# Pacing of the first three expert weight loads on the sync engine's DMA queue

A Trainium2 kernel in raw Bass, reviewed for correctness before it was run.

## The reference

~~~python
import numpy as np
import jax
import jax.numpy as jnp
def _softmax(x, axis=-1):
    return jax.nn.softmax(x, axis=axis)
def _gelu(x):
    return jax.nn.gelu(x, approximate=True)
def _silu(x):
    return jax.nn.silu(x)
def _sigmoid(x):
    return jax.nn.sigmoid(x)
def _layernorm(x, axis=-1, eps=1e-05):
    m = jnp.mean(x, axis=axis, keepdims=True)
    v = jnp.var(x, axis=axis, keepdims=True)
    return (x - m) / jnp.sqrt(v + eps)
def _scatter_add(tgt, idx, src, axis=0):
    return tgt.at[idx].add(src)
def _segment_sum(src, seg, n):
    return jax.ops.segment_sum(src, seg, n)
kernel_name = 'mk_vit_tower_cls_d1_tok_img1024_r4_459782'
def setup_inputs(seed: int=0):
    np.random.seed(seed)
    _w = jnp.asarray
    def _rec_inputs():
        import jax
        import jax.numpy as jnp
        _rk = jax.random.key(seed)
        x = -0.00016672 + 0.999947 * jax.random.normal(jax.random.fold_in(_rk, 1), (16, 96, 96, 3), jnp.float32)
        cls_tok = 0.02 * jax.random.normal(jax.random.fold_in(_rk, 5), (1, 1, 256), jnp.float32)
        return (x, cls_tok)
    x, cls_tok = _rec_inputs()
    def _L0_tok_setup():
        import jax, jax.numpy as jnp
        import numpy as np
        P = 16
        E = 256
        def patchify(images, patch_size):
            B, H, W, C = images.shape
            hp, wp = (H // patch_size, W // patch_size)
            x = images.reshape(B, hp, patch_size, wp, patch_size, C)
            x = x.transpose(0, 1, 3, 2, 4, 5)
            return x.reshape(B, hp * wp, patch_size * patch_size * C)
        key = jax.random.key(seed)
        k_img, k_w, k_b, k_pos = jax.random.split(key, 4)
        B, H, W, C = (64, 96, 96, 3)
        patch_dim = P * P * C
        patch_count = H // P * (W // P)
        images = jax.random.normal(k_img, (B, H, W, C), dtype=jnp.float32)
        W_proj = jax.random.normal(k_w, (E, patch_dim), dtype=jnp.float32) * patch_dim ** (-0.5)
        b_proj = jax.random.normal(k_b, (E,), dtype=jnp.float32) * 0.02
        pos_emb = jax.random.normal(k_pos, (patch_count, E), dtype=jnp.float32) * 0.02
        return {'images': images, 'W_proj': W_proj, 'b_proj': b_proj, 'pos_emb': pos_emb}
    _L0_tok_all = _L0_tok_setup()
    _L0_tok_in = {k: v for k, v in _L0_tok_all.items() if k in ('W_proj', 'b_proj', 'pos_emb')}
    del _L0_tok_all
    def _L0_attn_setup():
        import jax, jax.numpy as jnp
        import numpy as np
        B, T, C = (2, 512, 256)
        H = 16
        D = C // H
        key = jax.random.key(seed)
        k1, k2, k3, k4, k5 = jax.random.split(key, 5)
        s = 0.02
        return {'x': jax.random.normal(k1, (B, T, C), dtype=jnp.float32), 'W_qkv': jax.random.normal(k2, (C, 3 * C), dtype=jnp.float32) * s, 'b_qkv': jnp.zeros((3 * C,), dtype=jnp.float32), 'W_out': jax.random.normal(k3, (C, C), dtype=jnp.float32) * s, 'b_out': jnp.zeros((C,), dtype=jnp.float32)}
    _L0_attn_all = _L0_attn_setup()
    _L0_attn_in = {k: v for k, v in _L0_attn_all.items() if k in ('W_qkv', 'b_qkv', 'W_out', 'b_out')}
    del _L0_attn_all
    def _L0_ffn_setup():
        import jax, jax.numpy as jnp
        import numpy as np
        E, D, F, GATE_DIM = (8, 256, 1024, 16)
        B, T = (2, 512)
        key = jax.random.key(seed)
        ks = jax.random.split(key, 7)
        s = 0.02
        return {'hidden_states': jax.random.normal(ks[0], (B, T, D), dtype=jnp.float32), 'w_red': jax.random.normal(ks[1], (D, GATE_DIM), dtype=jnp.float32) * s, 'wg': jax.random.normal(ks[2], (E, GATE_DIM), dtype=jnp.float32), 'w1': jax.random.normal(ks[3], (E, D, F), dtype=jnp.float32) * s, 'b1': jax.random.normal(ks[4], (E, F), dtype=jnp.float32) * s, 'w2': jax.random.normal(ks[5], (E, F, D), dtype=jnp.float32) * s, 'b2': jax.random.normal(ks[6], (E, D), dtype=jnp.float32) * s}
    _L0_ffn_all = _L0_ffn_setup()
    _L0_ffn_in = {k: v for k, v in _L0_ffn_all.items() if k in ('w_red', 'wg', 'w1', 'b1', 'w2', 'b2')}
    del _L0_ffn_all
    return {'x': x, 'cls_tok': cls_tok, 'L0_tok_W_proj': _L0_tok_in['W_proj'], 'L0_tok_b_proj': _L0_tok_in['b_proj'], 'L0_tok_pos_emb': _L0_tok_in['pos_emb'], 'L0_attn_W_qkv': _L0_attn_in['W_qkv'], 'L0_attn_b_qkv': _L0_attn_in['b_qkv'], 'L0_attn_W_out': _L0_attn_in['W_out'], 'L0_attn_b_out': _L0_attn_in['b_out'], 'L0_ffn_w_red': _L0_ffn_in['w_red'], 'L0_ffn_wg': _L0_ffn_in['wg'], 'L0_ffn_w1': _L0_ffn_in['w1'], 'L0_ffn_b1': _L0_ffn_in['b1'], 'L0_ffn_w2': _L0_ffn_in['w2'], 'L0_ffn_b2': _L0_ffn_in['b2']}
def reference(x, cls_tok, L0_tok_W_proj, L0_tok_b_proj, L0_tok_pos_emb, L0_attn_W_qkv, L0_attn_b_qkv, L0_attn_W_out, L0_attn_b_out, L0_ffn_w_red, L0_ffn_wg, L0_ffn_w1, L0_ffn_b1, L0_ffn_w2, L0_ffn_b2):
    import jax
    import jax.numpy as jnp
    def _L0_tok_ref(images, W_proj, b_proj, pos_emb):
        import jax, jax.numpy as jnp
        import numpy as np
        P = 16
        E = 256
        def patchify(images, patch_size):
            B, H, W, C = images.shape
            hp, wp = (H // patch_size, W // patch_size)
            x = images.reshape(B, hp, patch_size, wp, patch_size, C)
            x = x.transpose(0, 1, 3, 2, 4, 5)
            return x.reshape(B, hp * wp, patch_size * patch_size * C)
        patches = patchify(images, P)
        out = jnp.einsum('bnd,ed->bne', patches, W_proj) + b_proj + pos_emb[None, :, :]
        return out
    def _L0_attn_ref(x, W_qkv, b_qkv, W_out, b_out):
        import jax, jax.numpy as jnp
        import numpy as np
        B, T, C = (2, 512, 256)
        H = 16
        D = C // H
        Bx, Tx, Cx = x.shape
        qkv = x @ W_qkv + b_qkv
        q, k, v = jnp.split(qkv, 3, axis=-1)
        def heads(t):
            return t.reshape(Bx, Tx, H, D).transpose(0, 2, 1, 3)
        q, k, v = (heads(q), heads(k), heads(v))
        att = jnp.einsum('bhtd,bhsd->bhts', q, k) / np.sqrt(D).astype(np.float32)
        causal = jnp.tril(jnp.ones((Tx, Tx), dtype=bool))
        att = jnp.where(causal[None, None], att, -jnp.inf)
        att = jax.nn.softmax(att, axis=-1)
        out = jnp.einsum('bhts,bhsd->bhtd', att, v)
        out = out.transpose(0, 2, 1, 3).reshape(Bx, Tx, Cx)
        return out @ W_out + b_out
    def _L0_ffn_ref(hidden_states, w_red, wg, w1, b1, w2, b2):
        import jax, jax.numpy as jnp
        import numpy as np
        E, D, F, GATE_DIM = (8, 256, 1024, 16)
        B, T = (2, 512)
        b, t, c = hidden_states.shape
        x = hidden_states.reshape(-1, c)
        red = x @ w_red
        wg_n = wg / jnp.maximum(jnp.linalg.norm(wg, axis=1, keepdims=True), 0.0001)
        logits = red @ wg_n.T
        gates = jax.nn.softmax(logits, axis=1)
        idx = jnp.argmax(gates, axis=1)
        scores = jnp.take_along_axis(gates, idx[:, None], axis=1)
        h = jax.nn.gelu(jnp.einsum('td,edf->etf', x, w1) + b1[:, None, :], approximate=False)
        y = jnp.einsum('etf,efd->etd', h, w2) + b2[:, None, :]
        out = jnp.take_along_axis(y, idx[None, :, None], axis=0)[0]
        out = out * scores
        return out.reshape(b, t, c)
    h = _L0_tok_ref(x, L0_tok_W_proj, L0_tok_b_proj, L0_tok_pos_emb)
    h = jnp.concatenate([jnp.broadcast_to(cls_tok, (h.shape[0], 1, h.shape[2])), h], axis=1)
    h = h + _L0_attn_ref(_layernorm(h, axis=-1), L0_attn_W_qkv, L0_attn_b_qkv, L0_attn_W_out, L0_attn_b_out)
    h = h + _L0_ffn_ref(_layernorm(h, axis=-1), L0_ffn_w_red, L0_ffn_wg, L0_ffn_w1, L0_ffn_b1, L0_ffn_w2, L0_ffn_b2)
    return h
_drawn_inputs = setup_inputs
def setup_inputs(seed=0):
    import zlib
    import numpy as np
    out = dict(_drawn_inputs(seed))
    spreads = {'L0_attn_b_qkv': (0.0, 0.1), 'L0_attn_b_out': (0.0, 0.1)}
    factors = {'cls_tok': 2.821,
     'L0_tok_b_proj': 2.733,
     'L0_tok_pos_emb': 2.832,
     'L0_ffn_w_red': 2.805,
     'L0_ffn_wg': 2.794,
     'L0_ffn_w1': 2.737,
     'L0_ffn_b1': 8.0,
     'L0_ffn_b2': 8.0}
    for name, (base, spread) in spreads.items():
        noise = np.random.default_rng([zlib.crc32(name.encode()), seed]).standard_normal(out[name].shape)
        drawn = base * np.exp(spread * noise) if base else spread * noise
        out[name] = jnp.asarray(drawn.astype(out[name].dtype))
    for name, factor in factors.items():
        out[name] = (out[name] * factor).astype(out[name].dtype)
    return out
~~~

## The kernel before

This version passed the check below.

Parts that the change does not touch are left out, as marked.

~~~python
from contextlib import ExitStack
import numpy as np
import concourse.bass as bass
from concourse import mybir
ALU = mybir.AluOpType
ACT = mybir.ActivationFunctionType
F32 = mybir.dt.float32
BF16 = mybir.dt.bfloat16
U32 = mybir.dt.uint32
I32 = mybir.dt.int32
AX = mybir.AxisListType
B, PATCHES, D, HEADS, DH = 16, 36, 256, 16, 16
S = PATCHES + 1
T = B * S
P = 128
NT = -(-T // P)
TP = NT * P
TAIL = T - (NT - 1) * P
PD = 768
KE = PD // P
KD = D // P
HH = HEADS // KD
HS = HH * S
PAIRS = B // 2
ROW_B = 64
ROWS = ROW_B + S
HQ = HEADS // 4
QS = HQ * S
ALLS = HEADS * S
GH = 3
CH = -(-HEADS // GH)
GS = GH * S
VW = DH + 1
VI = HEADS * VW
HALF = T // 2
HALF_T = -(-HALF // P)
E, F = 8, 1024
FT = F // P
OVF = (T + E * (P - 1)) // P - E
RING = 4
EPS = 1e-5
WARM = 6
NOROW = 1024
APART = 1024
BY_PE = 3
EARLY = 3
ROW = 2 * D + 128
ONCHIP = 2
_F = {}
# ... lines 50 to 55 left out
NF = _at
_B = {}
# ... lines 58 to 61 left out
NB = _at
PROJ_AT = {-(-min(P * (j + 1), T) // (2 * S)) - 1 + 3: j for j in range(NT)}
STEPS = max(PROJ_AT) + 1
LAST = PAIRS - 1
SPLIT = ((0, 32), (32, S))
VALUES_AT = (0, 1, 2, 2, 6)
DV = D + E
def constants():
# ... lines 70 to 89 left out
    def putb(name, v):
        a, b = _B[name]
        cb[:, a:b] = v
    putb("seat", (p[:, None] < S) & (p[:, None] == np.arange(ROWS)[None] % ROW_B))
    causal = np.where((np.arange(S)[None] <= p[:, None]) | (p[:, None] >= S), 0.0, -1e30)
    putb("causal", np.tile(causal, (1, HH)))
    putb("ones", 1.0)
    putb("before", p[:, None] < p[None])
    putb("base", np.tile(APART // P * (1 + np.arange(E)), NT)[None])
    slot = np.arange(ONCHIP * P)
    iota = (APART * (1 + slot // P) + slot % P).astype(np.float32).reshape(1, ONCHIP * P)
    return cf, cb.astype(np.dtype("bfloat16")), iota
def vit_tower(nc, embed_in, places_in, b_proj, w_qkv, b_qk, b_v, w_out, w_out_t, b_out, b_out_c, wg, w_red_t, w1, b1, w2, b2,
              cf_d, cb_d, iota_d, out):
    ctx = ExitStack()
    with ctx:
        def sb(name, shape, dt=F32):
            return ctx.enter_context(nc.sbuf_tensor(name, shape, dt))
        def sem(name):
            return ctx.enter_context(nc.semaphore(name))
        slot_d = nc.dram_tensor("slot_scratch", [(E + 1) * APART, ROW], F32, kind="Internal").ap()
        of_expert = slot_d[APART:, :].rearrange("(e a) n -> a e n", a=APART)
        v_d = nc.dram_tensor("v_scratch", [TP, D], F32, kind="Internal").ap()
        cf = sb("cf", [P, NF])
        cb = sb("cb", [P, NB], BF16)
        def C(name):
            a, b = _F[name]
            return cf[:, a:b]
        def CB(name):
            a, b = _B[name]
            return cb[:, a:b]
        ident = C("ident")
        iota = sb("iota", [P, ONCHIP * P])
        pos = sb("pos", [P, NT, D])
        bproj = sb("bproj", [P, D])
        wqkv = sb("wqkv", [P, KD, 3 * D + E])
        wout = sb("wout", [P, KD, D + E])
        bqk = sb("bqk", [P, 2 * KD])
        bqs = sb("bqs", [P, KD])
        bkm = sb("bkm", [P, HQ])
        bv = sb("bv", [P, KD])
        bout = sb("bout", [P, D])
        b1s = sb("b1s", [P, E, FT])
        b1o = sb("b1o", [P, OVF, FT])
        b2s = sb("b2s", [P, E, D])
        b2o = sb("b2o", [P, OVF, D])
        wgs = sb("wgs", [E, 16])
        wgsq = sb("wgsq", [E, 16])
        wgn = sb("wgn", [E, 16])
        wgv = sb("wgv", [E, 4])
        wgnt = sb("wgnt", [16, E])
        wredt = sb("wredt", [16, D])
        wmean = sb("wmean", [16, 2])
        woutt = sb("woutt", [P, KD, D])
        boutc = sb("boutc", [P, KD])
        Gc = wqkv[:, :, 3 * D:3 * D + E]
        WG = wout[:, :, D:D + E]
        bo = sb("bo", [P, E])
        std = sb("std", [P, NT])
        early = sb("early", [P, KE * (TP + D)])
        emb = early[:, :].rearrange("p (k n) -> p k n", k=KE)
        vbd = sb("vbd", [GS, B * VI])
        h = sb("h", [P, NT, D + E])
        xnt = sb("xnt", [P, KD, TP])
        qt = sb("qt", [P, KD, TP])
        wide = sb("wide", [P, KD * B * QS])
        kbd = wide[:, :].rearrange("p (c b h s) -> p c b h s", c=KD, b=B, h=HQ)
        place32 = wide[:, 0:NT * ONCHIP * P].rearrange("p (j s) -> p j s", j=NT)
        probs = sb("probs", [ROWS, 2, CH * GS])
        probst = sb("probst", [GS, 2, CH * ROWS])
        negmax = sb("negmax", [ROWS, 2, HEADS])
        rsum = sb("rsum", [ROWS, 2, HEADS])
        o = sb("o", [ROWS, 2, D])
        ot = sb("ot", [P, KD, TP])
        stats = sb("stats", [P, NT, 6])
        mv = sb("mv", [P, NT, 2])
        veps = sb("veps", [P, NT])
        rstd = sb("rstd", [P, NT])
        stats2 = sb("stats2", [P, NT, 6])
        mv2 = sb("mv2", [P, NT, 2])
        veps2 = sb("veps2", [P, NT])
        rstd2 = sb("rstd2", [P, NT])
        shift2 = sb("shift2", [P, NT])
        hz = sb("hz", [P, NT, ROW])
        nil = sb("nil", [P, ROW])
        xn = hz[:, :, D:2 * D]
        hG = h[:, :, D:D + E]
        blank = nil[:, 0:D].bitcast(BF16)
        hz_id = hz[:, :, :].bitcast(U32)[:, :, 2 * D]
        hz_score = hz[:, :, 2 * D + 1]
        lg = sb("lg", [P, NT, E])
        lmax = sb("lmax", [P, NT])
        prio = sb("prio", [P, NT, E])
        best = sb("best", [P, NT])
        hotb = sb("hotb", [P, NT, E], BF16)
        low = sb("low", [P, NT, E])
        elow = sb("elow", [P, NT, E])
        esum = sb("esum", [P, NT])
        rtmp = sb("rtmp", [P, NT, E])
        key = sb("key", [P, NT])
        keyu = sb("keyu", [P, NT], U32)
        over = sb("over", [P, E, OVF])
        novf = sb("novf", [P, E])
        cnt = sb("cnt", [P, E])
        pre = sb("pre", [P, E, E])
        incl = sb("incl", [P, E])
        excl = sb("excl", [P, E])
        tcmp = sb("tcmp", [P, OVF, E])
        teid = sb("teid", [P, OVF])
        meta = sb("meta", [P, 2 * OVF + 1], I32)
        orow = sb("orow", [P, OVF])
        obase = sb("obase", [P, OVF])
        obefore = sb("obefore", [P, OVF, E])
        spare = sb("spare", [P, 1])
        at = [0]
        def late(n):
            at[0] += n
            return early[:, at[0] - n:at[0]]
        rows = late(RING * ROW).rearrange("p (r n) -> p r n", r=RING)
        more = wide[:, NT * ONCHIP * P:NT * ONCHIP * P + (E - RING) * ROW].rearrange("p (r n) -> p r n", r=E - RING)
        gt = late(2 * FT * P).rearrange("p (b f n) -> p b f n", b=2, f=FT)
        xt = late(2 * KD * P).rearrange("p (b k n) -> p b k n", b=2, k=KD)
        yout = pos[:, 0:2, :]
        hsum = sb("hsum", [P, 2, D])
        def row_of(t):
            r = t % E
            return rows[:, r, :] if r < RING else more[:, r - RING, :]
        w1s = sb("w1s", [P, RING, KD, F])
        w2s = sb("w2s", [P, RING, FT, D])
        vrow = hz[:, :, 0:D]
        v3 = [w[0:GS, RING - 1, :, :].rearrange("p a b -> p (a b)").rearrange("p (b d) -> p b d", d=D)
              for w in (w1s, w2s)]
        ps = ctx.enter_context(nc.psum_tensor("ps", [P, 8, 512], F32))
        BP, BO, BZ = 4, 6, 7
        QK_BANK = ((3, 4, 0, 1), (7, 6, 7, 7))
        BC, BIN, BX = 3, 0, ((6, 5), (BZ, 4))
        PROJ_BANK = (BZ, BZ, BZ, 1, 2)
        cum = ps[:, BC, 0:NT * E]
        cntp = ps[:, BIN, 240:240 + E]
        wg_ps = ps[:, 6, 16:16 + KD * E].rearrange("p (c e) -> p c e", e=E)
        bo_ps = ps[:, 6, 40:40 + E]
        xg = hz[:, :, D:DV]
        def o_bank(u):
            return BO if u < LAST - 1 else LAST - u
        names = """loaded_pos loaded_bproj loaded_iota pos_ready loaded_cf loaded_cb loaded_wqkv loaded_wout loaded_bqk
            loaded_bv loaded_bout loaded_b1 loaded_b2 loaded_wg loaded_wred
            embedded h_saved veps_ready rstd_ready xn_ready xnt_ps xnt_ready vrow_ps vrow_ready vrow_stored
            wg_sq wg_norm wgn_ready wgnt_ps wgnt_ready wred_ready g_ps bqs_ready
            qk_ps k0_ready k1_ready q0_ready q1_ready v_zeroed v_ready pads_ready blank_ready wg_ready
            scores_ps shifted_ready lg_ready probs_ready probst_ps probst_ready o_ps o_ready ot_ps ot_ready
            hb_ready proj_ps veps2_ready rstd2_ready shift2_ready h2_ready z_pool z_act
            loaded_woutt loaded_boutc gc_ready wg_ps hg_ready
            hot_ready keyu_ready esum_ready score_ready cum_ps place32_dve
            nil_ready slots_cleared ids_ready spread spill_cleared soon_ps soon0_ready soon1_ready count_ps count_ready hsum_ready
            xt_ps xt_ready hidden_ps gelu_ready y_ps y_ready
            meta_ready
            dve_chain""".split()
        q = {n: sem(n) for n in names}
        loaded_emb = [sem(f"loaded_emb{k}") for k in range(KE)]
        loaded_v = [sem(f"loaded_v{g}") for g in range(2)]
        loaded_w = [sem(f"loaded_w{r}") for r in range(RING)]
        scattered = [sem(f"scattered{b}") for b in range(2)]
        gathered = [sem(f"gathered{t}") for t in range(E)]
        block = ctx.enter_context(nc.Block())
        def tile_of(t):
            b1t = b1s[:, t, :] if t < E else b1o[:, t - E, :]
            b2t = b2s[:, t, :] if t < E else b2o[:, t - E, :]
            return t % RING, b1t, b2t
        @block.sync
        def _(sp):
            for k in range(KE):
                sp.dma_start(emb[:, k, :], embed_in[k]).then_inc(loaded_emb[k], 16)
            sp.dma_start(pos[:, :, :], places_in).then_inc(q["loaded_pos"], 16)
            sp.dma_start(wqkv[:, :, 0:3 * D], w_qkv.rearrange("(k p) n -> p k n", p=P)).then_inc(q["loaded_wqkv"], 16)
            sp.dma_start(cb[:, :], cb_d).then_inc(q["loaded_cb"], 16)
            sp.dma_start(wout[:, :, 0:D], w_out.rearrange("(k p) n -> p k n", p=P)).then_inc(q["loaded_wout"], 16)
            sp.dma_start(woutt[:, :, :], w_out_t.rearrange("(k p) n -> p k n", p=P)).then_inc(q["loaded_woutt"], 16)
            def load_expert(t):
                r = t % RING
                if t >= RING:
                    sp.wait_ge(q["y_ps"], t - RING + 1)
                sp.dma_start(w1s[:, r, :, :], w1[t].rearrange("(k p) f -> p k f", p=P)).then_inc(loaded_w[r], 16)
                sp.dma_start(w2s[:, r, :, :], w2[t].rearrange("(k p) d -> p k d", p=P)).then_inc(loaded_w[r], 16)
            sp.dma_start(bout[:, :], b_out.partition_broadcast(P)).then_inc(q["loaded_bout"], 16)
            sp.wait_ge(q["nil_ready"], 2)
            sp.dma_start(of_expert[0:P, :, :], nil[:, :].unsqueeze(1).to_broadcast([P, E, ROW]))\
              .then_inc(q["slots_cleared"], 16)
            for g, (j0, j1) in enumerate(((0, HALF_T), (HALF_T, NT))):
                sp.wait_ge(q["vrow_ready"], j1)
                sp.dma_start(v_d[j0 * P:j1 * P, :].rearrange("(j p) d -> p j d", p=P), vrow[:, j0:j1, :])\
                  .then_inc(q["vrow_stored"], 16)
                sp.wait_ge(q["vrow_stored"], 16 * (g + 1))
                of_half = v_d[g * HALF:(g + 1) * HALF, :].rearrange("(b s) d -> s b d", s=S)
                for r in range(GH):
                    for s0, s1 in SPLIT:
                        sp.dma_start(v3[g][r * S + s0:r * S + s1, :, :], of_half[s0:s1, :, :]).then_inc(loaded_v[g], 16)
            sp.dma_start(iota[:, :], iota_d.partition_broadcast(P).rearrange("p o n -> p (o n)"))\
              .then_inc(q["loaded_iota"], 16)
            sp.dma_start(b1s[:, :, :], b1).then_inc(q["loaded_b1"], 16)
            for t in range(RING - 1):
                load_expert(t)
            for e in range(0, E, 2):
                sp.dma_start(b2s[:, e:e + 2, :], b2[e:e + 2].partition_broadcast(P)).then_inc(q["loaded_b2"], 16)
            sp.wait_ge(q["v_ready"], PAIRS)
            load_expert(RING - 1)
            def load_rows(t):
                sp.dma_start(row_of(t), of_expert[0:P, t, :]).then_inc(gathered[t], 16)
            sp.wait_ge(q["spread"], 16 * NT)
            for t in (*range(ONCHIP, RING), *range(ONCHIP), *range(RING, E)):
                load_rows(t)
            for t in range(RING, E):
                load_expert(t)
            sp.wait_ge(q["meta_ready"], 1)
            n = sp.value_load(meta[0:1, 2 * OVF:2 * OVF + 1], min_val=0, max_val=OVF)
            with sp.If(n > 0):
                for t in range(E):
                    sp.wait_ge(gathered[t], 16)
                for i in range(OVF):
                    sp.dma_start(of_expert[(i + 1) * P:(i + 2) * P, :, :], nil[:, :].unsqueeze(1).to_broadcast([P, E, ROW]))\
                      .then_inc(q["spill_cleared"], 16)
                sp.wait_ge(q["spread"], 16 * 2 * NT)
            for i in range(OVF):
                with sp.If(n > i):
                    e = sp.value_load(meta[0:1, i:i + 1], min_val=0, max_val=E - 1)
                    row = sp.value_load(meta[0:1, OVF + i:OVF + i + 1], min_val=0, max_val=(E + 1) * APART - P)
                    r = (E + i) % RING
                    sp.wait_ge(q["y_ps"], E + i - RING + 1)
                    sp.dma_start(w1s[:, r, :, :],
                                 w1[bass.ds(e, 1)].rearrange("o (k p) f -> p (o k) f", p=P)).then_inc(loaded_w[r], 16)
                    sp.dma_start(w2s[:, r, :, :],
                                 w2[bass.ds(e, 1)].rearrange("o (k p) d -> p (o k) d", p=P)).then_inc(loaded_w[r], 16)
                    sp.dma_start(b1o[:, i, :],
                                 b1[:, bass.ds(e, 1), :].rearrange("p o f -> p (o f)")).then_inc(loaded_w[r], 16)
                    sp.dma_start(b2o[:, i, :], b2[bass.ds(e, 1)].partition_broadcast(P).rearrange("p o d -> p (o d)"))\
                      .then_inc(loaded_w[r], 16)
                    sp.wait_ge(scattered[i % 2], 16 * (i // 2 + 1))
                    sp.dma_start(row_of(E + i), slot_d[bass.ds(row, P), :]).then_inc(gathered[i], 16)
            for b in range(2):
                sp.wait_ge(scattered[b], 16 * E // 2)
        @block.scalar
        def _(act):
            act.dma_start(wgs[:, :], wg).then_inc(q["loaded_wg"], 16)
            act.dma_start(cf[:, :], cf_d).then_inc(q["loaded_cf"], 16)
            act.dma_start(wredt[:, :], w_red_t).then_inc(q["loaded_wred"], 16)
            act.dma_start(bproj[:, :], b_proj.partition_broadcast(P)).then_inc(q["loaded_bproj"], 16)
            act.dma_start(bqk[:, :], b_qk).then_inc(q["loaded_bqk"], 16)
            act.dma_start(bv[:, :], b_v).then_inc(q["loaded_bv"], 16)
            act.dma_start(boutc[:, :], b_out_c).then_inc(q["loaded_boutc"], 16)
            def save_turned(j):
                act.wait_ge(q["xnt_ps"], j + 1)
                nc.scalar.activation(xnt[:, :, j * P:(j + 1) * P],
                                     ps[:, 5 + 2 * (j % 2), 0:KD * P].rearrange("p (k n) -> p k n", k=KD),
                                     ACT.Copy).then_inc(q["xnt_ready"], 1)
            def save_values(j):
                act.wait_ge(q["vrow_ps"], j + 1)
                nc.scalar.activation(hz[:, j, 0:DV], ps[:, VALUES_AT[j], 0:DV], ACT.Copy).then_inc(q["vrow_ready"], 1)
            def second_rows(j):
                act.wait_ge(q["veps2_ready"], j + 1)
                nc.scalar.activation(hz[:, j, 0:D], ps[:, PROJ_BANK[j], 0:D], ACT.Copy)
                act.wait_ge(q["shift2_ready"], j - BY_PE + 1)
                nc.scalar.activation(hz[:, j, D:2 * D], ps[:, PROJ_BANK[j], 0:D], ACT.Identity,
                                     bias=shift2[:, j:j + 1], scale=rstd2[:, j:j + 1]).then_inc(q["z_act"], 1)
            def second_keys(a):
                act.wait_ge(q["qk_ps"], 4 * a + 2)
                for hd in range(HQ):
                    m = nc.scalar.activation(kbd[:, 1, a * B // 2:(a + 1) * B // 2, hd, :],
                                             ps[:, QK_BANK[a][1], 0:HALF].rearrange("p (b s) -> p b s", s=S),
                                             ACT.Identity, bias=bkm[:, hd:hd + 1], scale=C("kmask")[:, hd:hd + 1])
                m.then_inc(q["k1_ready"], 1)
            def second_queries(a):
                act.wait_ge(q["qk_ps"], 4 * a + 4)
                nc.scalar.activation(qt[:, 1, a * HALF:(a + 1) * HALF], ps[:, QK_BANK[a][3], 0:HALF],
                                     ACT.Identity, bias=bqs[:, 1:2], scale=DH ** -0.5).then_inc(q["q1_ready"], 1)
            def exponentials(u):
                act.wait_ge(q["shifted_ready"], u + 1)
                nc.scalar.activation(probs[:, u % 2, 0:ALLS], probs[:, u % 2, 0:ALLS], ACT.Exp).then_inc(q["probs_ready"], 1)
            save_turned(0)
            save_turned(1)
            save_values(0)
            save_turned(2)
            save_values(1)
            save_values(2)
            for j in range(HALF_T, NT):
                save_turned(j)
            act.wait_ge(q["bqs_ready"], 1)
            act.wait_ge(q["pads_ready"], 1)
            second_keys(0)
            second_queries(0)
            for j in range(HALF_T, NT):
                save_values(j)
            exponentials(0)
            second_keys(1)
            act.wait_ge(q["loaded_bv"], 16)
            def save_output(u):
                act.wait_ge(q["ot_ps"], u + 1)
                for c in range(KD):
                    src = ps[:, o_bank(u), VI + c * ROWS:VI + c * ROWS + 2 * ROW_B].rearrange("p (a s) -> p a s", a=2)[:, :, 0:S]
                    nc.scalar.activation(ot[:, c, u * 2 * S:(u + 1) * 2 * S].rearrange("p (a s) -> p a s", a=2),
                                         src, ACT.Identity, bias=bv[:, c:c + 1]).then_inc(q["ot_ready"], 1)
            def save_probs(u):
                if u >= 2:
                    act.wait_ge(q["o_ps"], u - 1)
                for half in range(2):
                    act.wait_ge(q["probst_ps"], 2 * u + half + 1)
                    nc.scalar.activation(probst[:, u % 2, half * GH * ROWS:(half + 1) * GH * ROWS],
                                         ps[0:GS, BP + half, 0:GH * ROWS], ACT.Copy).then_inc(q["probst_ready"], 1)
            def weigh(j):
                act.wait_ge(q["rstd2_ready"], j + 1)
                nc.scalar.activation(elow[:, j, :], low[:, j, :], ACT.Exp, scale=rstd2[:, j:j + 1],
                                     accum_out=esum[:, j:j + 1]).then_inc(q["esum_ready"], 1)
            for i in range(1, PAIRS):
                if i >= 3:
                    save_output(i - 3)
                save_probs(i - 1)
                exponentials(i)
                if i == 2:
                    second_queries(1)
            save_output(PAIRS - 3)
            save_probs(LAST)
            for u in range(PAIRS - 2, PAIRS):
                save_output(u)
            act.wait_ge(q["hot_ready"], 1)
            for j in range(EARLY):
                weigh(j)
            for j in range(BY_PE, NT):
                second_rows(j)
            for t in range(ONCHIP):
                act.wait_ge(q["soon_ps"], KD * t + 1)
                nc.scalar.activation(xt[:, t, 0, :], ps[:, BX[t][0], 0:P], ACT.Copy).then_inc(q["soon0_ready"], 1)
            act.wait_ge(q["hot_ready"], 2)
            for j in range(EARLY, NT):
                weigh(j)
            nc.scalar.activation(spare[:, :], low[:, 0, 0:1], ACT.Gelu)
            act.wait_ge(q["loaded_b1"], 16)
            def gelu(t):
                b1t = tile_of(t)[1]
                if t >= 2:
                    act.wait_ge(q["y_ps"], t - 1)
                for f in range(FT):
                    if f % 4 == 0:
                        act.wait_ge(q["hidden_ps"], 2 * t + f // 4 + 1)
                    nc.scalar.activation(gt[:, t % 2, f, :],
                                         ps[:, 2 * (t % 2) + f // 4, (f % 4) * P:(f % 4 + 1) * P],
                                         ACT.Gelu, bias=b1t[:, f:f + 1]).then_inc(q["gelu_ready"], 1)
            for t in range(E):
                gelu(t)
            act.wait_ge(q["meta_ready"], 1)
            n = act.value_load(meta[0:1, 2 * OVF:2 * OVF + 1], min_val=0, max_val=OVF)
            for i in range(OVF):
                with act.If(n > i):
                    act.wait_ge(loaded_w[i % RING], 32 * 2 + 64)
                    gelu(E + i)
        @block.tensor
        def _(pe):
            def embed(k, j):
                return nc.tensor.matmul(ps[:, j, 0:D], emb[:, k, j * P:(j + 1) * P], emb[:, k, TP:TP + D],
                                        start=(k == 0), stop=(k == KE - 1))
            pe.wait_ge(q["blank_ready"], 1)
            for _ in range(WARM):
                nc.tensor.matmul(ps[:, BZ, :], blank[:, 0:P], blank, start=True, stop=True)
            for k in range(KE - 3):
                pe.wait_ge(loaded_emb[k], 16)
                for j in range(NT):
                    embed(k, j)
                if k == 1:
                    pe.wait_ge(q["wgn_ready"], 1)
                    nc.tensor.transpose(ps[0:16, BZ, 0:E], wgn[:, :], ident[0:E, 0:E]).then_inc(q["wgnt_ps"], 1)
                if k == KE - 4:
                    pe.wait_ge(q["wgnt_ready"], 1)
                    pe.wait_ge(q["wred_ready"], 1)
                    for c in range(KD):
                        m = nc.tensor.matmul(ps[:, BZ, 16 + c * E:16 + (c + 1) * E], wredt[:, c * P:(c + 1) * P],
                                             wgnt[:, :], start=True, stop=True)
                    m.then_inc(q["g_ps"], 1)
            for k in range(KE - 3, KE):
                pe.wait_ge(loaded_emb[k], 16)
            for j in range(NT):
                for k in range(KE - 3, KE):
                    m = embed(k, j)
                m.then_inc(q["embedded"], 1)
                if j == NT - 2:
                    pe.wait_ge(q["gc_ready"], 1)
                    pe.wait_ge(q["loaded_woutt"], 16)
                    for c in range(KD):
                        for k in range(KD):
                            nc.tensor.matmul(wg_ps[:, c, :], woutt[:, k, c * P:(c + 1) * P], Gc[:, k, :],
                                             start=(k == 0), stop=(k == KD - 1))
                    pe.wait_ge(q["loaded_boutc"], 16)
                    for k in range(KD):
                        m = nc.tensor.matmul(bo_ps, boutc[:, k:k + 1].to_broadcast([P, P]), Gc[:, k, :],
                                             start=(k == 0), stop=(k == KD - 1))
                    m.then_inc(q["wg_ps"], 1)
            def turn_normalised(j):
                pe.wait_ge(q["xn_ready"], j + 1)
                if j >= 2:
                    pe.wait_ge(q["xnt_ready"], j - 1)
                for k in range(KD):
                    m = nc.tensor.transpose(ps[:, 5 + 2 * (j % 2), k * P:(k + 1) * P], xn[:, j, k * P:(k + 1) * P], ident)
                m.then_inc(q["xnt_ps"], 1)
            def value_rows(j):
                pe.wait_ge(q["xnt_ready"], j + 1)
# ... lines 491 to 671 left out
            def hidden(t):
                r = t % RING
                pe.wait_ge(loaded_w[r], 32 * (t // RING + 1) + (32 if t >= E else 0))
                if t == 0:
                    pe.wait_ge(q["count_ready"], 1)
# ... lines 677 to 682 left out
                for f in range(FT):
                    for k in range(KD):
                        m = nc.tensor.matmul(ps[:, 2 * (t % 2) + f // 4, (f % 4) * P:(f % 4 + 1) * P],
                                             w1s[:, r, k, f * P:(f + 1) * P], xt[:, t % 2, k, :],
                                             start=(k == 0), stop=(k == KD - 1))
                    if f % 4 == 3:
                        m.then_inc(q["hidden_ps"], 1)
            def down(t):
# ... lines 691 to 693 left out
                for f in range(FT):
                    if t == 1 and f == FT // 2:
                        turn_rows(2)
                    pe.wait_ge(q["gelu_ready"], FT * t + f + 1)
                    m = nc.tensor.matmul(ps[:, 4 + t % 2, 0:D], gt[:, t % 2, f, :], w2s[:, r, f, :],
                                         start=(f == 0), stop=(f == FT - 1))
                m.then_inc(q["y_ps"], 1)
# ... lines 701 to 720 left out
        def _(dve):
# ... lines 722 to 726 left out
            V = nc.vector
# ... lines 728 to 1017 left out
_OUT = ((B, S, D), "float32")
def kernel(**inputs):
# ... lines 1020 to 1028 left out
    places[:T] = np.tile(rows, (B, 1))
# ... lines 1030 to 1034 left out
    arrays = {
# ... lines 1036 to 1046 left out
        "w_red_t": a["L0_ffn_w_red"].T,
        "w1": a["L0_ffn_w1"],
        "b1": a["L0_ffn_b1"].reshape(E, FT, P).transpose(2, 0, 1),
        "w2": a["L0_ffn_w2"],
        "b2": a["L0_ffn_b2"],
        "const_f32": cf,
# ... lines 1053 to 1057 left out
    args = [nc.dram_tensor(n, v.shape, mybir.dt.from_np(v.dtype), kind="ExternalInput").ap() for n, v in arrays.items()]
    out = nc.dram_tensor("out", [T, D], F32, kind="ExternalOutput").ap()
# ... lines 1060 to 1063 left out
~~~

## The change

The change limits how many of the early expert weight transfers are in flight together. The loads of experts 0 to 2 no longer go out back to back. Each expert's `w1` load is held until the previous expert's first load has landed, and each `w2` load until both of the previous expert's loads have landed. Earlier experts should then get the bandwidth first, while the ring slots, the semaphores and the consumers' waits stay as they were.

~~~diff
--- before.py
+++ after.py
@@ -286,9 +286,14 @@
             sp.dma_start(iota[:, :], iota_d.partition_broadcast(P).rearrange("p o n -> p (o n)"))\
               .then_inc(q["loaded_iota"], 16)
             sp.dma_start(b1s[:, :, :], b1).then_inc(q["loaded_b1"], 16)
             for t in range(RING - 1):
-                load_expert(t)
+                if t:
+                    sp.wait_ge(loaded_w[t - 1], 16)
+                sp.dma_start(w1s[:, t, :, :], w1[t].rearrange("(k p) f -> p k f", p=P)).then_inc(loaded_w[t], 16)
+                if t:
+                    sp.wait_ge(loaded_w[t - 1], 32)
+                sp.dma_start(w2s[:, t, :, :], w2[t].rearrange("(k p) d -> p k d", p=P)).then_inc(loaded_w[t], 16)
             for e in range(0, E, 2):
                 sp.dma_start(b2s[:, e:e + 2, :], b2[e:e + 2].partition_broadcast(P)).then_inc(q["loaded_b2"], 16)
             sp.wait_ge(q["v_ready"], PAIRS)
             load_expert(RING - 1)
~~~

## The check

The check is the build for the chip, then a run in the instruction-level simulator with its race detector on. The run must end, and the outputs must be finite and agree with the reference within bounds. The ways it can end:

A. it passes
B. a data race: two accesses to the same memory (SBUF, PSUM or DRAM) that nothing orders, a PSUM bank conflict among them
C. a semaphore race: a wait that different increments can meet, or an increment or clear that is not ordered with a wait and can change what the wait sees
D. deadlock or hang: instructions wait on each other for ever, whether the build finds the cycle, the simulator stops, or the run times out
E. NaN or inf turns up in an output or on the way
F. wrong values: finite, but they differ from the reference by more than the check allows
G. a read of memory that was never written or still holds another tile's data, or an access out of bounds
H. the build refuses the kernel: no space, an operand or instruction that the hardware rules do not allow, or a check of the builder such as low-precision accumulation
I. the chip stops the program with an error

## The review, before the run

Only the timing of the sync engine's issue changes, so the main risks are semaphore counts, progress and ring-slot reuse.

**Destinations.** The new loads write `w1s[:, t, :, :]` and `w2s[:, t, :, :]` for t = 0, 1, 2. For these t, `r = t % RING` equals t, so slots, source slices and rearranges match `load_expert`. The staged values `v3` use slot `RING - 1` = 3 only. That slot is still loaded after `sp.wait_ge(q["v_ready"], PAIRS)`. Safe.

**Totals.** Each of `loaded_w[0..2]` still gets 16 + 16 = 32 in the first round. PE waits for `32 * (t // RING + 1)`, which is 32 for t < 4 and 64 for t = 4 to 7. Overflow tiles add 64, giving 128, and both PE and ACT wait for 128. Safe.

**Second round.** `load_expert(t)` for t ≥ RING waits on `y_ps` first. PE reaches that increment only after its own wait for 32, so later increments cannot mix with the first round. Safe.

**Progress.** The new waits depend only on DMAs that the same queue has already issued, and those need nothing further from SP. The b2 loads, slot 3 and the row loads are merely later. No cycle.

**Data ordering.** No compute consumes data on the strength of the new waits. PE still needs the full 32, so neither a stale weight nor a value change follows. Shapes, dtypes and space are unchanged.

**The new intermediate waits.** These are the doubtful place. The trips run as follows:

- t = 0: w1[0] and w2[0] are issued back to back, both with `then_inc(loaded_w[0], 16)` and no wait between them.
- t = 1: `sp.wait_ge(loaded_w[t - 1], 16)` waits for `loaded_w[0]` ≥ 16 while both DMAs are in flight. w1[0] alone can supply 16, w2[0] alone can, or 8 from each can.
- t = 1, second wait: `loaded_w[0]` ≥ 32 is the full total and is unambiguous. w1[1] is already in flight by then, and w2[1] follows.
- t = 2: `loaded_w[1]` ≥ 16 has the same fault. w1[1] was issued earlier, but nothing waited for it before w2[1] was issued on the same semaphore.

Issue order on one queue does not settle this. The Trainium skill's page "DMA: Bandwidth & Descriptors" says a DMA spreads over up to 16 engines that finish independently. It also says completion is not FIFO per issuing engine, and that two in-flight DMAs sharing a semaphore can jointly satisfy an intermediate count. A wait for 16 therefore does not identify w1 as landed.

The surrounding code avoids this pattern in the lines shown. There is one semaphore per `loaded_emb[k]` and per `gathered[t]`. `scattered[b]` alternates between two. `vrow_stored` is waited for after each single store. Waits on a semaphore shared by several DMAs, such as `spread` at `16 * NT`, are for the whole sum. Before the change, `loaded_w` was only waited for at complete pairs.

A detector that checks which increments can meet a wait should reject `loaded_w[0]` ≥ 16, even though its only effect is pacing. The way out is that the simulator treats same-queue DMAs as completing in order, or checks only memory accesses. In that case the kernel passes, because everything else is sound. Separate w1 and w2 semaphores, or waiting only for 32, would remove the ambiguity.

Least trusted line: `sp.wait_ge(loaded_w[t - 1], 16)`.

Chances: A 22%, B 2%, C 72%, D 1%, E 0.5%, F 0.5%, G 0.5%, H 1%, I 0.5%.

Forecast: C

## The result

The version failed with a semaphore race.

~~~text
SemaphoreRace: SP (I-89) waits for semaphore $199 loaded_w0 >= 16, which can be met by SP (I-86) (incremented it to 16) and also by SP (I-87) (incremented it to 32): on hardware the wait may pass after either.
~~~

## The repair

A later version passed the same check. Against the failing version:

~~~diff
--- before.py
+++ after.py
@@ -282,23 +282,21 @@
                 of_half = v_d[g * HALF:(g + 1) * HALF, :].rearrange("(b s) d -> s b d", s=S)
                 for r in range(GH):
                     for s0, s1 in SPLIT:
                         sp.dma_start(v3[g][r * S + s0:r * S + s1, :, :], of_half[s0:s1, :, :]).then_inc(loaded_v[g], 16)
             sp.dma_start(iota[:, :], iota_d.partition_broadcast(P).rearrange("p o n -> p (o n)"))\
               .then_inc(q["loaded_iota"], 16)
             sp.dma_start(b1s[:, :, :], b1).then_inc(q["loaded_b1"], 16)
             for t in range(RING - 1):
                 if t:
-                    sp.wait_ge(loaded_w[t - 1], 16)
-                sp.dma_start(w1s[:, t, :, :], w1[t].rearrange("(k p) f -> p k f", p=P)).then_inc(loaded_w[t], 16)
-                if t:
                     sp.wait_ge(loaded_w[t - 1], 32)
-                sp.dma_start(w2s[:, t, :, :], w2[t].rearrange("(k p) d -> p k d", p=P)).then_inc(loaded_w[t], 16)
+                load_expert(t)
+            sp.wait_ge(loaded_w[RING - 2], 32)
             for e in range(0, E, 2):
                 sp.dma_start(b2s[:, e:e + 2, :], b2[e:e + 2].partition_broadcast(P)).then_inc(q["loaded_b2"], 16)
             sp.wait_ge(q["v_ready"], PAIRS)
             load_expert(RING - 1)
             def load_rows(t):
                 sp.dma_start(row_of(t), of_expert[0:P, t, :]).then_inc(gathered[t], 16)
             sp.wait_ge(q["spread"], 16 * NT)
             for t in (*range(ONCHIP, RING), *range(ONCHIP), *range(RING, E)):
                 load_rows(t)
~~~

## Why

**The fault.** The change splits the two loads of an expert with waits, but both loads still count on one semaphore, `loaded_w[t]`. In the first trip `if t:` is false. `w1[0]` and `w2[0]` are therefore issued back to back, each with `.then_inc(loaded_w[t], 16)`, and nothing waits between them.

In the second trip SP reaches `sp.wait_ge(loaded_w[t - 1], 16)`, which is `loaded_w[0]` ≥ 16. Two increments of 16 may be outstanding at that point. Either load can bring the count to 16 on its own, so the wait cannot tell `w1[0]` from `w2[0]`.

**The message.** It names `loaded_w0 >= 16`, and the only wait in the printed code that asks `loaded_w[0]` for 16 is that one. The first two increments of this semaphore come from the first trip's two loads. In code order I-86, counted to 16, is therefore the `w1[0]` load, and I-87, counted to 32, is the `w2[0]` load. The waiter is SP itself. Issuing both loads on SP's own queue did not make their completions ordered in the checker's eyes.

The next trip has the same shape. `loaded_w[1]` ≥ 16 comes after both loads of expert 1 have been issued, with nothing waiting for either. The message does not reach that trip, so a second report there is not run.

The other new wait, `sp.wait_ge(loaded_w[t - 1], 32)`, is sound. It asks for the sum of everything issued on that semaphore so far. The next increments come from `load_expert(t)` for t ≥ RING, which SP issues later in its own order and only after a `y_ps` wait.

**The repair.** Deleting `sp.wait_ge(loaded_w[t - 1], 16)` removes the race. The remaining `sp.wait_ge(loaded_w[t - 1], 32)` now stands before both loads of the trip, so the previous expert's two loads must both have landed first. Both increments are needed to reach 32, so only one state can satisfy the wait. This cures the ambiguity rather than hiding it.

The cure changes the pacing. In the failing version `w1[1]` could start while one of expert 0's loads was still in flight. In the repair it cannot.

Two lines of the repair have nothing to do with the race:

- `load_expert(t)` replaces the written-out DMA lines. For t < RING it skips its `y_ps` wait and issues the same two transfers with the same increments.
- `sp.wait_ge(loaded_w[RING - 2], 32)` holds the `b2s` loads until expert 2 has landed. It is one more full-count wait and adds only pacing.

**What stays open.** One way to keep finer pacing would be one semaphore for `w1` and another for `w2`, with the consumers' waits changed to match; not run. Nothing shown gives the speed of either version, or says whether the failing version's outputs would have matched the reference.

## On a chip

On a chip the wait could pass with `w1[0]` only partly landed, because each load posts its 16 increments from engines that finish independently; this rests on the Trainium skill's page "DMA: Bandwidth & Descriptors". By the printed code the harm would be to pacing only: the wait gates just the issue of `w1[1]` into a different slot, and PE's consumer wait still asks for the full 32. No chip run is shown.

## The review in hindsight

The review named both the fault and the letter. The deciding step was listing what was in flight at the wait: "w1[0] and w2[0] are issued back to back, both with `then_inc(loaded_w[0], 16)` and no wait between them". It then asked which increments could supply the 16. It did not let the shared queue stand in for completion order, and it separated the ambiguous 16 from the unambiguous 32. It also rightly said that the line costs no data, so a race in the values was not the likely result.

It held 22% back for a simulator that lets same-queue loads complete in order or checks only memory accesses; the message closes both.

One supporting remark is loose. It says waits on shared semaphores "such as `spread` at `16 * NT`, are for the whole sum". The code also waits for `16 * 2 * NT`, so `16 * NT` is only the first round's sum. What keeps that round apart needed its own check; the verdict does not depend on it.

## What to carry to other kernels

When a new wait asks for part of a semaphore's count, list every increment that can be outstanding at that point. If two DMAs on that semaphore are in flight, a wait for one DMA's worth names neither of them, even when one engine issued both on one queue. For DMAs whose increments nothing orders, as here, check that the wait asks for the full sum issued so far, as the repair's does, and that no later increment on that semaphore, unless it is ordered after all of these, can arrive before the wait has passed. A wait meant only for pacing is judged by the same rule as one that guards data.
